# A change to a kernel

A Trainium2 kernel in Tile for eight cores. Each change is traced through the code before it is run; then its result is given, and at the end why.

## The inputs

From the reference program:

~~~python
kernel_name = 'mk_cond_resid_d2_seqx_r2_10ffca'
_drawn_inputs = setup_float32
def setup_float32(seed: int=0):
    np.random.seed(seed)
    _w = jnp.asarray
    def _rec_inputs():
        import jax
        import jax.numpy as jnp
        _rk = jax.random.key(0)
        x = -7.109e-05 + 0.9999 * jax.random.normal(jax.random.fold_in(_rk, 1), (8, 1024, 512), jnp.float32)
        _lenS = 1024 - jax.random.randint(jax.random.fold_in(_rk, 7), (8,), 0, max(1, 1024 // 4) + 1, jnp.int32)
        _lenS2 = 1024 - jax.random.randint(jax.random.fold_in(_rk, 8), (8,), 0, max(1, 1024 // 4) + 1, jnp.int32)
        cond_1024 = -0.00356592 + 0.997978 * jax.random.normal(jax.random.fold_in(_rk, 11), (8, 512), jnp.float32)
        return (x, cond_1024)
    x, cond_1024 = _rec_inputs()
    def _L0_cond_setup():
        import jax, jax.numpy as jnp
        import numpy as np
        import math
        N, T, D, H = (128, 256, 512, 512)
        key = jax.random.key(0)
        k1, k2, k3, k4 = jax.random.split(key, 4)
        x = jax.random.normal(k1, (N, T, D), dtype=jnp.float32)
        h0 = jax.random.normal(k2, (N, H), dtype=jnp.float32)
        Wx = jax.random.normal(k3, (D, H), dtype=jnp.float32) / math.sqrt(D)
        Wh = jax.random.normal(k4, (H, H), dtype=jnp.float32) / math.sqrt(H)
        b = jnp.zeros((H,), dtype=jnp.float32)
        return {'x': x, 'h0': h0, 'Wx': Wx, 'Wh': Wh, 'b': b}
    _L0_cond_all = _L0_cond_setup()
    _L0_cond_in = {k: v for k, v in _L0_cond_all.items() if k in ('Wx', 'Wh', 'b')}
    del _L0_cond_all
    def _L1_cond_setup():
        import jax, jax.numpy as jnp
        import numpy as np
        N, T, D, H = (128, 256, 512, 512)
        key = jax.random.key(0)
        k1, k2, k3, k4 = jax.random.split(key, 4)
        x = jax.random.normal(k1, (N, T, D), dtype=jnp.float32)
        h0 = jax.random.normal(k2, (N, H), dtype=jnp.float32)
        Wx = jax.random.normal(k3, (D, H), dtype=jnp.float32) / np.sqrt(D)
        Wh = jax.random.normal(k4, (H, H), dtype=jnp.float32) / np.sqrt(H)
        b = jnp.zeros((H,), dtype=jnp.float32)
        return {'x': x, 'h0': h0, 'Wx': Wx, 'Wh': Wh, 'b': b}
    _L1_cond_all = _L1_cond_setup()
    _L1_cond_in = {k: v for k, v in _L1_cond_all.items() if k in ('Wx', 'Wh', 'b')}
    del _L1_cond_all
    return {'x': x, 'cond_1024': cond_1024, 'L0_cond_Wx': _L0_cond_in['Wx'], 'L0_cond_Wh': _L0_cond_in['Wh'], 'L0_cond_b': _L0_cond_in['b'], 'L1_cond_Wx': _L1_cond_in['Wx'], 'L1_cond_Wh': _L1_cond_in['Wh'], 'L1_cond_b': _L1_cond_in['b']}
def setup_float32(seed=0):
    import zlib
    import numpy as np
    out = dict(_drawn_inputs(seed))
    spreads = {'L0_cond_b': (0.0, 0.1), 'L1_cond_b': (0.0, 0.1)}
    factors = {}
    for name, (base, spread) in spreads.items():
        noise = np.random.default_rng([zlib.crc32(name.encode()), seed]).standard_normal(out[name].shape)
        drawn = base * np.exp(spread * noise) if base else spread * noise
        out[name] = jnp.asarray(drawn.astype(out[name].dtype))
    for name, factor in factors.items():
        out[name] = (out[name] * factor).astype(out[name].dtype)
    return out
def setup_inputs():
    return {k: jnp.asarray(v).astype(jnp.bfloat16) for k, v in setup_float32(0).items()}
~~~

## The kernel

This version passes the check below.

~~~python
import concourse.bass as bass
import concourse.tile as tile
from concourse import mybir
from concourse.libnrt import PhysicalAddress, get_dma_mask_from_physical, logical_to_physical_core_id
from concourse.masks import make_identity
BF = mybir.dt.bfloat16
F32 = mybir.dt.float32
AF = mybir.ActivationFunctionType
ALU = mybir.AluOpType
ET = mybir.EngineType
T = 1024
D = 512
K = 4
L = 22
C = (T + L - 1) // L
NP = L // 2
CL = T - (C - 1) * L
WARM = (14, 13)
WARMUPS = 8
TOL = D * 2.0 ** -16
def input_shard_spec():
    return {
        "x": (("core_a", "core_b", "hbm"), None, None),
        "cond_1024": (("core_a", "core_b", "hbm"), None),
    }
def cols(j):
    return C if j < CL else C - 1
def kernel(tc, ins, outs):
    nc = tc.nc
    x = ins["x"][0]
    out = outs[0][:, :, :]
    import contextlib
    st = contextlib.ExitStack()
    with st:
        pool = st.enter_context(tc.sbuf_pool(name="sb", bufs=1))
        wpool = st.enter_context(tc.sbuf_pool(name="warm", bufs=2))
        ps_chain = st.enter_context(tc.psum_pool(name="psc", bufs=1))
        ps_xw = st.enter_context(tc.psum_pool(name="psx", bufs=2))
        ps_tr = st.enter_context(tc.psum_pool(name="pst", bufs=2))
        rows = pool.tile([2 * C, NP, D], BF, name="rows")
        xs = own = [rows[:, i] for i in range(NP)]
        own1 = pool.tile([C, D], BF, name="own1")
        wx = [pool.tile([128, K, D], BF, name=f"wx{l}") for l in range(2)]
        wh = [pool.tile([128, K, D], BF, name=f"wh{l}") for l in range(2)]
        bT = [pool.tile([128, K], BF, name=f"b{l}") for l in range(2)]
        h0T = pool.tile([128, K], BF, name="h0T")
        def load_x(engs, i, m=1):
            n = cols(2 * i)
            for jj in range(2):
                src = bass.AP(x.tensor, x.offset + (2 * i + jj) * D, [[L * D, n], [2 * D, m], [1, D]])
                engs[jj].dma_start(out=rows[jj * C:jj * C + n, i:i + m], in_=src)
        def load_w(eng, t, name, ks=range(K)):
            src = ins[name].rearrange("(k p) h -> p k h", p=128)
            ks = list(ks)
            eng.dma_start(out=t[:, ks[0]:ks[-1] + 1], in_=src[:, ks[0]:ks[-1] + 1])
        seq = [L - WARM[0] + s for s in range(WARM[0])] + list(range(L - WARM[0]))
        pairs = []
        for j in seq:
            if j // 2 not in pairs:
                pairs.append(j // 2)
        warmer = pool.tile([128, 512], BF, name="warmer")
        nc.vector.memset(warmer[:], 0.0)
        load_x([nc.sync, nc.scalar], pairs[0])
        load_w(nc.sync, wx[0], "L0_cond_Wx", [0, 1])
        load_w(nc.scalar, wx[0], "L0_cond_Wx", [2, 3])
        load_x([nc.sync, nc.sync], pairs[1])
        load_w(nc.scalar, wh[0], "L0_cond_Wh")
        with nc.allow_non_contiguous_dma(reason="bias columns"):
            nc.gpsimd.dma_start(out=bT[0][:], in_=ins["L0_cond_b"].rearrange("(k p) -> p k", p=128))
            nc.gpsimd.dma_start(out=h0T[:], in_=ins["cond_1024"][0].rearrange("(k p) -> p k", p=128))
            nc.gpsimd.dma_start(out=bT[1][:], in_=ins["L1_cond_b"].rearrange("(k p) -> p k", p=128))
        ident = pool.tile([128, 128], BF, name="ident")
        make_identity(nc, ident[:])
        nc.vector.memset(rows[:, CL // 2:NP], 0.0)
        for i, m in ((6, 2), (8, 3), (0, 4)):
            load_x([nc.sync, nc.sync], i, m)
        load_w(nc.sync, wx[1], "L1_cond_Wx")
        load_w(nc.sync, wh[1], "L1_cond_Wh")
        xT = [pool.tile([128, K, 2, C], BF, name=f"xT{i}") for i in range(NP)]
        x2T = [pool.tile([128, K, 2, C], BF, name=f"x2T{i}") for i in range(NP)]
        xw = [[pool.tile([128, K, C], F32, name=f"xw{l}_{j}") for j in range(L)] for l in range(2)]
        hT = [[pool.tile([128, K, 2, C], BF, name=f"hT{l}_{i}") for i in range(NP)] for l in range(2)]
        wend = [pool.tile([128, K, C], BF, name=f"wend{l}") for l in range(2)]
        ones = pool.tile([128, 128], BF, name="ones")
        nc.vector.memset(ones[:], 1.0)
        okl = pool.tile([128, 2], F32, name="okl")
        ok_mine = pool.tile([128, 1], F32, name="ok_mine")
        ok_all = pool.tile([128, 8, 1], F32, name="ok_all")
        ok_i = pool.tile([128, 1], mybir.dt.int32, name="ok_i")
        biasF = [pool.tile([128, K], F32, name=f"bF{l}") for l in range(2)]
        big = pool.tile([2 * C, 7, NP, D], BF, name="big")
        chain = [[ps_chain.tile([128, K, 128], F32, name=f"ch{l}{q}")[:, :, 0:C] for q in range(2)] for l in range(2)]
        for n in range(WARMUPS):
            pw = ps_xw.tile([128, 512], F32, name="pw", tag="pxw")
            nc.tensor.matmul(pw[:], lhsT=warmer[:, :128], rhs=warmer[:], start=True, stop=True)
        for l in range(2):
            for q in range(2):
                nc.tensor.matmul(chain[l][q], lhsT=warmer[:, :128], rhs=warmer[:, :K * C].rearrange("p (a b) -> p a b", a=K),
                                 start=True, stop=True, skip_group_check=True)
        for l in range(2):
            nc.vector.tensor_copy(biasF[l][:], bT[l][:])
            nc.vector.tensor_copy(wend[l][:, :, 0:1], h0T[:].unsqueeze(2))
        def transposes(i):
            pt = ps_tr.tile([128, K, 2 * C], BF, name="ptr", tag="pt")
            for m in range(K):
                nc.tensor.transpose(pt[:, m, :], xs[i][:, m * 128:(m + 1) * 128], ident[0:2 * C, 0:2 * C])
            nc.vector.tensor_copy(xT[i][:].rearrange("p k j c -> p k (j c)"), pt[:])
        def xw_unit(l, j):
            src = (xT if l == 0 else x2T)[j // 2]
            p = ps_xw.tile([128, K, 128], F32, name="pxw", tag="pxw")
            for m in range(K):
                for k in range(K):
                    nc.tensor.matmul(p[:, m, 0:C], lhsT=wx[l][:, k, m * 128:(m + 1) * 128],
                                     rhs=src[:, k, j % 2], start=(k == 0), stop=(k == K - 1))
            nc.vector.tensor_tensor(out=xw[l][j][:], in0=p[:, :, 0:C],
                                    in1=biasF[l][:].unsqueeze(2).to_broadcast([128, K, C]), op=ALU.add)
        def out_unit(i):
            p = ps_tr.tile([2 * C, D], F32, name="pout", tag="pt")
            for m in range(K):
                nc.tensor.matmul(p[:, m * 128:(m + 1) * 128], lhsT=x2T[i][:, m].rearrange("p j c -> p (j c)"), rhs=ident[:],
                                 start=True, stop=False)
                nc.tensor.matmul(p[:, m * 128:(m + 1) * 128], lhsT=hT[1][i][:, m].rearrange("p j c -> p (j c)"), rhs=ident[:],
                                 start=False, stop=True)
            nc.vector.tensor_copy(own[i][:], p[:])
        def out_half(jj, dst):
            p = ps_tr.tile([C, D], F32, name="pouth", tag="pt")
            for m in range(K):
                nc.tensor.matmul(p[:, m * 128:(m + 1) * 128], lhsT=x2T[0][:, m, jj], rhs=ident[:], start=True, stop=False)
                nc.tensor.matmul(p[:, m * 128:(m + 1) * 128], lhsT=hT[1][0][:, m, jj], rhs=ident[:], start=False, stop=True)
            nc.vector.tensor_copy(dst, p[:])
        state = {}
        def seed(l, s):
            W = WARM[l]
            q = s % 2
            if s < W:
                j = L - W + s
                nc.vector.tensor_copy(chain[l][q][:, :, 1:C], xw[l][j][:, :, 0:C - 1])
            else:
                nc.vector.tensor_copy(chain[l][q], xw[l][s - W][:])
        def step(l, s):
            W = WARM[l]
            q = s % 2
            warm = s < W
            lo = 1 if warm else 0
            if warm:
                dst = wend[l] if s == W - 1 else wpool.tile([128, K, C], BF, name=f"hw{l}", tag=f"hw{l}")
                dap = dst[:, :, lo:C]
                nxt = lambda k, a: dst[:, k, a:C]
            else:
                j = s - W
                dst = hT[l][j // 2]
                dap = dst[:, :, j % 2, :]
                nxt = lambda k, a: dst[:, k, j % 2, a:C]
            if s == 0:
                nc.scalar.activation(dap, xw[l][L - W][:, :, 0:C - 1], AF.Tanh)
            else:
                prev = state[l]
                for m in range(K):
                    for k in range(K):
                        nc.tensor.matmul(chain[l][q][:, m, lo:C], lhsT=wh[l][:, k, m * 128:(m + 1) * 128],
                                         rhs=prev(k, lo), start=False, stop=(k == K - 1), skip_group_check=True)
                nc.scalar.activation(dap, chain[l][q][:, :, lo:C], AF.Tanh)
            state[l] = nxt
        def check_layer(l):
            d = pool.tile([128, K, C - 1], F32, name=f"d{l}")
            d2 = pool.tile([128, K, C - 1], BF, name=f"dd{l}")
            eng = nc.gpsimd if l == 0 else nc.vector
            eng.tensor_tensor(out=d[:], in0=hT[l][NP - 1][:, :, 1, 0:C - 1], in1=wend[l][:, :, 1:C], op=ALU.subtract)
            eng.tensor_tensor(out=d2[:], in0=d[:], in1=d[:], op=ALU.mult)
            p = ps_tr.tile([128, C - 1], F32, name="pchk", tag="pt")
            for k in range(K):
                nc.tensor.matmul(p[:], lhsT=ones[:], rhs=d2[:, k], start=(k == 0), stop=(k == K - 1))
            le = pool.tile([128, C - 1], F32, name=f"le{l}")
            nc.vector.tensor_scalar(le[:], p[:], TOL, None, op0=ALU.is_le)
            nc.vector.tensor_reduce(out=okl[:, l:l + 1], in_=le[:], axis=mybir.AxisListType.X, op=ALU.min)
        ready = [set(), set()]
        done = [-1, -1]
        seeded = [0, 0]
        have_xT = set()
        def pos(l, s):
            return L - WARM[l] + s if s < WARM[l] else s - WARM[l]
        def seed_ahead(l):
            S = WARM[l] + L
            while done[l] >= 0 and seeded[l] + 1 < S and seeded[l] + 1 <= done[l] + 2:
                s = seeded[l] + 1
                if pos(l, s) not in ready[l]:
                    break
                seed(l, s)
                seeded[l] = s
        def make_unit(l, j):
            if j in ready[l]:
                return
            if l == 0 and j // 2 not in have_xT:
                transposes(j // 2)
                have_xT.add(j // 2)
            xw_unit(l, j)
            ready[l].add(j)
            seed_ahead(l)
        def run_step(l, s):
            assert s == 0 or seeded[l] >= s, (l, s)
            step(l, s)
            done[l] = s
            seed_ahead(l)
        def add_x2(j):
            i, jj = j // 2, j % 2
            nc.vector.tensor_tensor(out=x2T[i][:, :, jj], in0=xT[i][:, :, jj], in1=hT[0][i][:, :, jj], op=ALU.add)
        def l1_units(upto):
            for j in seq[:min(upto, L - 1) + 1]:
                make_unit(0, j)
        S1, S2 = WARM[0] + L, WARM[1] + L
        first2 = L - WARM[1]
        backlog = list(range(first2))
        l1_units(0)
        s2 = 0
        for s in range(S1):
            run_step(0, s)
            l1_units(s + (2 if s == 0 else 3))
            j = s - WARM[0]
            if j < 0:
                continue
            add_x2(j)
            if j - 1 >= first2:
                make_unit(1, j - 1)
            elif len(ready[0]) == L and backlog[0] < j:
                make_unit(1, backlog.pop(0))
            if j - 2 >= first2:
                run_step(1, s2)
                s2 += 1
        make_unit(1, L - 1)
        check_layer(0)
        for s in range(s2, S2):
            run_step(1, s)
            j = s - WARM[1]
            if j == 1:
                out_half(0, own[0][0:C])
            elif j == 2:
                out_half(1, own1[:])
            elif j >= 4 and j % 2 == 0:
                out_unit(j // 2 - 1)
            if s + 3 >= WARM[1] and s + 3 - WARM[1] in backlog:
                b = s + 3 - WARM[1]
                backlog.remove(b)
                make_unit(1, b)
        out_unit(NP - 1)
        check_layer(1)
        nc.vector.tensor_tensor(out=ok_mine[:], in0=okl[:, 0:1], in1=okl[:, 1:2], op=ALU.min)
        def out_rows(j, r):
            return bass.AP(out.tensor, out.offset + (r[0] * T + j) * D, [[L * D, cols(j)], [T * D, len(r)], [1, D]])
        def out_own(i, m, jj):
            return bass.AP(out.tensor, out.offset + (2 * i + jj) * D, [[L * D, cols(2 * i)], [2 * D, m], [1, D]])
        with tc.collective(replica_groups=[list(range(8))], shared_outs=[big[:], ok_all[:]], sems=NP + 2) as cc:
            for arm in tc.SwitchCoreId([ET.Pool, ET.SP], n=512):
                rank = arm.logical % 8
                if rank == 0:
                    cc.wait_entry_barrier(synchronizes=[big[:]])
                    inc = 0
                    for r in range(1, 8):
                        src = logical_to_physical_core_id(arm.logical + r, arm.node_id_4)
                        mask = get_dma_mask_from_physical(src, arm.pa.phys)
                        inc += bin(mask).count("1")
                    nc.sync.dma_start(out=out_own(0, 1, 0), in_=rows[0:C, 0:1])
                    nc.sync.dma_start(out=out_own(0, 1, 1), in_=own1[:].unsqueeze(1))
                    for jj in range(2):
                        src = big[jj * C:(jj + 1) * C, :, 0, :]
                        cc.wait_inc(cc.sems[NP * jj], inc, acquire=[src])
                        nc.sync.dma_start(out=out_rows(jj, range(1, 8)), in_=src)
                    for i0, m in ((1, 2), (3, 3), (6, 2), (8, 2), (10, 1)):
                        for i in range(i0, i0 + m):
                            n = cols(2 * i)
                            if m == 1:
                                for jj in range(2):
                                    nc.sync.dma_start(out=out_own(i, 1, jj), in_=rows[jj * C:jj * C + n, i:i + 1])
                            cc.wait_inc(cc.sems[i], inc, acquire=[big[:, :, i, :]])
                            for jj in range(2):
                                nc.sync.dma_start(out=out_rows(2 * i + jj, range(1, 8)), in_=big[jj * C:jj * C + n, :, i, :])
                        if m > 1:
                            for jj in range(2):
                                nc.sync.dma_start(out=out_own(i0, m, jj), in_=rows[jj * C:jj * C + n, i0:i0 + m])
                else:
                    dst = logical_to_physical_core_id(arm.logical - rank, arm.node_id_4)
                    pa = PhysicalAddress.from_phys(dst, arm.node_id_4)
                    mask = get_dma_mask_from_physical(arm.pa.phys, dst)
                    for jj in range(2):
                        cc.remote_dma(big[jj * C:(jj + 1) * C, rank - 1, 0, :], own[0][0:C] if jj == 0 else own1[:],
                                      remote_sem=cc.sems[NP * jj], pid=pa.pnc, routing_id=pa.rid, dma_engine_mask=mask)
                    for i in range(1, NP):
                        cc.remote_dma(big[:, rank - 1, i, :], own[i][:], remote_sem=cc.sems[i], pid=pa.pnc,
                                      routing_id=pa.rid, dma_engine_mask=mask)
            inc = cc.remote_dma_broadcast_einops(ok_all[:], ok_mine[:], remote_sem=cc.sems[NP + 1], repeat="R p f -> S p R f")
            cc.wait_inc(cc.sems[NP + 1], inc, acquire=[ok_all[:]])
        okm = pool.tile([128, 1], F32, name="okm")
        nc.vector.tensor_reduce(out=okm[:], in_=ok_all[:, :, 0], axis=mybir.AxisListType.X, op=ALU.min)
        nc.vector.tensor_copy(ok_i[:], okm[:])
        ok = nc.values_load(ok_i[0:1, 0:1], min_val=0, max_val=1)
        with tc.If(ok == 0):
            hb = [pool.tile([128, K], BF, name=f"hb{n}") for n in range(2)]
            pre = pool.tile([128, K], F32, name="pre")
            fb = pool.tile([2 * C, 8, D], BF, name="fb")
            for l in range(2):
                if l == 1:
                    for j in range(L):
                        add_x2(j)
                        xw_unit(1, j)
                nc.vector.tensor_copy(hb[0][:], h0T[:])
                with tc.For_i(0, C, 1) as c:
                    for j in range(L):
                        p = ps_tr.tile([128, K], F32, name="pseq", tag="pt")
                        for m in range(K):
                            for k in range(K):
                                nc.tensor.matmul(p[:, m:m + 1], lhsT=wh[l][:, k, m * 128:(m + 1) * 128],
                                                 rhs=hb[j % 2][:, k:k + 1], start=(k == 0), stop=(k == K - 1))
                        nc.vector.tensor_tensor(out=pre[:].unsqueeze(2), in0=p[:].unsqueeze(2),
                                                in1=xw[l][j][:, :, bass.ds(c, 1)], op=ALU.add)
                        nc.scalar.activation(hb[1 - j % 2][:], pre[:], AF.Tanh)
                        nc.vector.tensor_copy(hT[l][j // 2][:, :, j % 2, bass.ds(c, 1)], hb[1 - j % 2][:].unsqueeze(2))
            for i in range(NP):
                out_unit(i)
                with tc.collective(replica_groups=[list(range(8))], shared_outs=[fb[:]], sems=1) as cf:
                    inc = cf.remote_dma_broadcast_einops(fb[:], own[i][:], remote_sem=cf.sems[0], repeat="R p f -> S p R f")
                    cf.wait_inc(cf.sems[0], inc, acquire=[fb[:]])
                for jj in range(2):
                    nc.sync.dma_start(out=out_rows(2 * i + jj, range(8)), in_=fb[jj * C:jj * C + cols(2 * i)])
~~~

## The check

Each version is built for the chip and then run in the instruction-level simulator with its race detector on. The run must end, and the outputs must be finite and agree with the reference within bounds. A version can fail by a data race, a semaphore race, a deadlock, NaN or inf, wrong values, a read of memory that it has not written, or a refusal by the build. The simulator fills memory that was never written with NaN and refuses most reads of bytes that still belong to an earlier tile. Tile gives a tile its slot at its first write; tiles of one tag take their slots in the order in which the code first writes them, while other ready work may be reordered; a deadlock over slots is found when the kernel is built.

## Change 1, to the kernel above

~~~diff
--- before.py
+++ after.py
@@ -16,7 +16,7 @@
 NP = L // 2
 CL = T - (C - 1) * L
 WARM = (14, 13)
-WARMUPS = 8
+WARMUPS = 6
 TOL = D * 2.0 ** -16
 def input_shard_spec():
     return {
@@ -39,7 +39,7 @@
         ps_tr = st.enter_context(tc.psum_pool(name="pst", bufs=2))
         rows = pool.tile([2 * C, NP, D], BF, name="rows")
         xs = own = [rows[:, i] for i in range(NP)]
-        own1 = pool.tile([C, D], BF, name="own1")
+        own1 = [pool.tile([C, D], BF, name=f"own1_{i}") for i in range(2)]
         wx = [pool.tile([128, K, D], BF, name=f"wx{l}") for l in range(2)]
         wh = [pool.tile([128, K, D], BF, name=f"wh{l}") for l in range(2)]
         bT = [pool.tile([128, K], BF, name=f"b{l}") for l in range(2)]
@@ -59,7 +59,12 @@
             if j // 2 not in pairs:
                 pairs.append(j // 2)
         warmer = pool.tile([128, 512], BF, name="warmer")
+        ident = pool.tile([128, 128], BF, name="ident")
+        ones = pool.tile([128, 128], BF, name="ones")
         nc.vector.memset(warmer[:], 0.0)
+        nc.vector.memset(rows[:, CL // 2:NP], 0.0)
+        nc.vector.memset(ones[:], 1.0)
+        make_identity(nc, ident[:])
         load_x([nc.sync, nc.scalar], pairs[0])
         load_w(nc.sync, wx[0], "L0_cond_Wx", [0, 1])
         load_w(nc.scalar, wx[0], "L0_cond_Wx", [2, 3])
@@ -69,10 +74,7 @@
             nc.gpsimd.dma_start(out=bT[0][:], in_=ins["L0_cond_b"].rearrange("(k p) -> p k", p=128))
             nc.gpsimd.dma_start(out=h0T[:], in_=ins["cond_1024"][0].rearrange("(k p) -> p k", p=128))
             nc.gpsimd.dma_start(out=bT[1][:], in_=ins["L1_cond_b"].rearrange("(k p) -> p k", p=128))
-        ident = pool.tile([128, 128], BF, name="ident")
-        make_identity(nc, ident[:])
-        nc.vector.memset(rows[:, CL // 2:NP], 0.0)
-        for i, m in ((6, 2), (8, 3), (0, 4)):
+        for i, m in ((6, 1), (7, 1), (8, 3), (0, 4)):
             load_x([nc.sync, nc.sync], i, m)
         load_w(nc.sync, wx[1], "L1_cond_Wx")
         load_w(nc.sync, wh[1], "L1_cond_Wh")
@@ -81,30 +83,25 @@
         xw = [[pool.tile([128, K, C], F32, name=f"xw{l}_{j}") for j in range(L)] for l in range(2)]
         hT = [[pool.tile([128, K, 2, C], BF, name=f"hT{l}_{i}") for i in range(NP)] for l in range(2)]
         wend = [pool.tile([128, K, C], BF, name=f"wend{l}") for l in range(2)]
-        ones = pool.tile([128, 128], BF, name="ones")
-        nc.vector.memset(ones[:], 1.0)
         okl = pool.tile([128, 2], F32, name="okl")
         ok_mine = pool.tile([128, 1], F32, name="ok_mine")
         ok_all = pool.tile([128, 8, 1], F32, name="ok_all")
         ok_i = pool.tile([128, 1], mybir.dt.int32, name="ok_i")
-        biasF = [pool.tile([128, K], F32, name=f"bF{l}") for l in range(2)]
         big = pool.tile([2 * C, 7, NP, D], BF, name="big")
         chain = [[ps_chain.tile([128, K, 128], F32, name=f"ch{l}{q}")[:, :, 0:C] for q in range(2)] for l in range(2)]
-        for n in range(WARMUPS):
-            pw = ps_xw.tile([128, 512], F32, name="pw", tag="pxw")
-            nc.tensor.matmul(pw[:], lhsT=warmer[:, :128], rhs=warmer[:], start=True, stop=True)
-        for l in range(2):
-            for q in range(2):
-                nc.tensor.matmul(chain[l][q], lhsT=warmer[:, :128], rhs=warmer[:, :K * C].rearrange("p (a b) -> p a b", a=K),
-                                 start=True, stop=True, skip_group_check=True)
-        for l in range(2):
-            nc.vector.tensor_copy(biasF[l][:], bT[l][:])
-            nc.vector.tensor_copy(wend[l][:, :, 0:1], h0T[:].unsqueeze(2))
-        def transposes(i):
-            pt = ps_tr.tile([128, K, 2 * C], BF, name="ptr", tag="pt")
-            for m in range(K):
+        def busy(n):
+            for _ in range(n):
+                pw = ps_xw.tile([128, 512], F32, name="pw", tag="pxw")
+                nc.tensor.matmul(pw[:], lhsT=warmer[:, :128], rhs=warmer[:], start=True, stop=True)
+        pts = {}
+        def transposes(i, half):
+            if half == 0:
+                pts[i] = ps_tr.tile([128, K, 2 * C], BF, name="ptr", tag="pt")
+            pt = pts[i]
+            for m in (2 * half, 2 * half + 1):
                 nc.tensor.transpose(pt[:, m, :], xs[i][:, m * 128:(m + 1) * 128], ident[0:2 * C, 0:2 * C])
-            nc.vector.tensor_copy(xT[i][:].rearrange("p k j c -> p k (j c)"), pt[:])
+            if half == 1:
+                nc.vector.tensor_copy(xT[i][:].rearrange("p k j c -> p k (j c)"), pt[:])
         def xw_unit(l, j):
             src = (xT if l == 0 else x2T)[j // 2]
             p = ps_xw.tile([128, K, 128], F32, name="pxw", tag="pxw")
@@ -113,21 +110,21 @@
                     nc.tensor.matmul(p[:, m, 0:C], lhsT=wx[l][:, k, m * 128:(m + 1) * 128],
                                      rhs=src[:, k, j % 2], start=(k == 0), stop=(k == K - 1))
             nc.vector.tensor_tensor(out=xw[l][j][:], in0=p[:, :, 0:C],
-                                    in1=biasF[l][:].unsqueeze(2).to_broadcast([128, K, C]), op=ALU.add)
-        def out_unit(i):
-            p = ps_tr.tile([2 * C, D], F32, name="pout", tag="pt")
+                                    in1=bT[l][:].unsqueeze(2).to_broadcast([128, K, C]), op=ALU.add)
+        def out_x(i, jj=None):
+            p = ps_tr.tile([128, D], F32, name="pout", tag="pt")
+            p = p[0:2 * C] if jj is None else p[0:C]
             for m in range(K):
-                nc.tensor.matmul(p[:, m * 128:(m + 1) * 128], lhsT=x2T[i][:, m].rearrange("p j c -> p (j c)"), rhs=ident[:],
-                                 start=True, stop=False)
-                nc.tensor.matmul(p[:, m * 128:(m + 1) * 128], lhsT=hT[1][i][:, m].rearrange("p j c -> p (j c)"), rhs=ident[:],
-                                 start=False, stop=True)
-            nc.vector.tensor_copy(own[i][:], p[:])
-        def out_half(jj, dst):
-            p = ps_tr.tile([C, D], F32, name="pouth", tag="pt")
+                lhsT = x2T[i][:, m].rearrange("p j c -> p (j c)") if jj is None else x2T[i][:, m, jj]
+                nc.tensor.matmul(p[:, m * 128:(m + 1) * 128], lhsT=lhsT, rhs=ident[:], start=(m == 0), stop=False,
+                                 skip_group_check=True)
+            return p
+        def out_h(p, i, dst, jj=None):
             for m in range(K):
-                nc.tensor.matmul(p[:, m * 128:(m + 1) * 128], lhsT=x2T[0][:, m, jj], rhs=ident[:], start=True, stop=False)
-                nc.tensor.matmul(p[:, m * 128:(m + 1) * 128], lhsT=hT[1][0][:, m, jj], rhs=ident[:], start=False, stop=True)
-            nc.vector.tensor_copy(dst, p[:])
+                lhsT = hT[1][i][:, m].rearrange("p j c -> p (j c)") if jj is None else hT[1][i][:, m, jj]
+                nc.tensor.matmul(p[:, m * 128:(m + 1) * 128], lhsT=lhsT, rhs=ident[:], start=False, stop=(m == K - 1),
+                                 skip_group_check=True)
+            nc.vector.tensor_copy(dst, p)
         state = {}
         def seed(l, s):
             W = WARM[l]
@@ -173,82 +170,93 @@
             le = pool.tile([128, C - 1], F32, name=f"le{l}")
             nc.vector.tensor_scalar(le[:], p[:], TOL, None, op0=ALU.is_le)
             nc.vector.tensor_reduce(out=okl[:, l:l + 1], in_=le[:], axis=mybir.AxisListType.X, op=ALU.min)
-        ready = [set(), set()]
-        done = [-1, -1]
-        seeded = [0, 0]
-        have_xT = set()
         def pos(l, s):
             return L - WARM[l] + s if s < WARM[l] else s - WARM[l]
-        def seed_ahead(l):
-            S = WARM[l] + L
-            while done[l] >= 0 and seeded[l] + 1 < S and seeded[l] + 1 <= done[l] + 2:
-                s = seeded[l] + 1
-                if pos(l, s) not in ready[l]:
-                    break
-                seed(l, s)
-                seeded[l] = s
-        def make_unit(l, j):
-            if j in ready[l]:
-                return
-            if l == 0 and j // 2 not in have_xT:
-                transposes(j // 2)
-                have_xT.add(j // 2)
-            xw_unit(l, j)
-            ready[l].add(j)
-            seed_ahead(l)
-        def run_step(l, s):
-            assert s == 0 or seeded[l] >= s, (l, s)
-            step(l, s)
-            done[l] = s
-            seed_ahead(l)
         def add_x2(j):
             i, jj = j // 2, j % 2
             nc.vector.tensor_tensor(out=x2T[i][:, :, jj], in0=xT[i][:, :, jj], in1=hT[0][i][:, :, jj], op=ALU.add)
-        def l1_units(upto):
-            for j in seq[:min(upto, L - 1) + 1]:
-                make_unit(0, j)
         S1, S2 = WARM[0] + L, WARM[1] + L
         first2 = L - WARM[1]
-        backlog = list(range(first2))
-        l1_units(0)
-        s2 = 0
-        for s in range(S1):
-            run_step(0, s)
-            l1_units(s + (2 if s == 0 else 3))
-            j = s - WARM[0]
-            if j < 0:
-                continue
-            add_x2(j)
-            if j - 1 >= first2:
-                make_unit(1, j - 1)
-            elif len(ready[0]) == L and backlog[0] < j:
-                make_unit(1, backlog.pop(0))
-            if j - 2 >= first2:
-                run_step(1, s2)
-                s2 += 1
-        make_unit(1, L - 1)
-        check_layer(0)
-        for s in range(s2, S2):
-            run_step(1, s)
-            j = s - WARM[1]
-            if j == 1:
-                out_half(0, own[0][0:C])
-            elif j == 2:
-                out_half(1, own1[:])
-            elif j >= 4 and j % 2 == 0:
-                out_unit(j // 2 - 1)
-            if s + 3 >= WARM[1] and s + 3 - WARM[1] in backlog:
-                b = s + 3 - WARM[1]
-                backlog.remove(b)
-                make_unit(1, b)
-        out_unit(NP - 1)
-        check_layer(1)
-        nc.vector.tensor_tensor(out=ok_mine[:], in0=okl[:, 0:1], in1=okl[:, 1:2], op=ALU.min)
+        with tc.manual_schedule(engines={ET.PE, ET.Activation, ET.DVE}):
+            busy(WARMUPS)
+            transposes(pairs[0], 0)
+            transposes(pairs[0], 1)
+            for l in range(2):
+                for q in range(2):
+                    nc.tensor.matmul(chain[l][q], lhsT=warmer[:, :128], start=True, stop=True, skip_group_check=True,
+                                     rhs=warmer[:, :K * C].rearrange("p (a b) -> p a b", a=K))
+            busy(1)
+            xw_unit(0, seq[0])
+            step(0, 0)
+            xw_unit(0, seq[1])
+            seed(0, 1)
+            transposes(pairs[1], 0)
+            transposes(pairs[1], 1)
+            busy(1)
+            xw_unit(0, seq[2])
+            seed(0, 2)
+            s2 = 0
+            backlog = 0
+            for s in range(1, S1):
+                j = s - WARM[0]
+                step(0, s)
+                if s + 2 < L:
+                    xw_unit(0, seq[s + 2])
+                if j - 1 >= first2:
+                    xw_unit(1, j - 1)
+                elif s + 2 >= L:
+                    xw_unit(1, backlog)
+                    backlog += 1
+                if j >= 0:
+                    add_x2(j)
+                if j - 1 > first2:
+                    seed(1, j - 1 - first2)
+                if s + 2 < S1:
+                    seed(0, s + 2)
+                if s == 1:
+                    transposes(pairs[2], 0)
+                    transposes(pairs[2], 1)
+                elif (s + 4) // 2 < NP:
+                    transposes(pairs[(s + 4) // 2], s % 2)
+                if s == 4:
+                    for l in range(2):
+                        nc.vector.tensor_copy(wend[l][:, :, 0:1], h0T[:].unsqueeze(2))
+                if j - 2 >= first2:
+                    step(1, s2)
+                    s2 += 1
+            xw_unit(1, L - 1)
+            step(1, s2)
+            seed(1, s2 + 1)
+            seed(1, s2 + 2)
+            xw_unit(1, backlog)
+            backlog += 1
+            check_layer(0)
+            po = {}
+            for s in range(s2 + 1, S2):
+                j = s - WARM[1]
+                step(1, s)
+                if backlog < first2 and (j <= 0 or j >= 5):
+                    xw_unit(1, backlog)
+                    backlog += 1
+                if s + 2 < S2:
+                    seed(1, s + 2)
+                if 1 <= j <= 4:
+                    i, jj = (j - 1) // 2, (j - 1) % 2
+                    out_h(po.pop(j - 1), i, own[i][0:C] if jj == 0 else own1[i][:], jj)
+                elif j >= 6 and j % 2 == 0:
+                    out_h(po.pop(j - 2), j // 2 - 1, own[j // 2 - 1])
+                if 0 <= j <= 3:
+                    po[j] = out_x(j // 2, j % 2)
+                elif j >= 5 and j % 2 == 1:
+                    po[j - 1] = out_x(j // 2)
+            out_h(po.pop(L - 2), NP - 1, own[NP - 1])
+            check_layer(1)
+            nc.vector.tensor_tensor(out=ok_mine[:], in0=okl[:, 0:1], in1=okl[:, 1:2], op=ALU.min)
         def out_rows(j, r):
             return bass.AP(out.tensor, out.offset + (r[0] * T + j) * D, [[L * D, cols(j)], [T * D, len(r)], [1, D]])
         def out_own(i, m, jj):
             return bass.AP(out.tensor, out.offset + (2 * i + jj) * D, [[L * D, cols(2 * i)], [2 * D, m], [1, D]])
-        with tc.collective(replica_groups=[list(range(8))], shared_outs=[big[:], ok_all[:]], sems=NP + 2) as cc:
+        with tc.collective(replica_groups=[list(range(8))], shared_outs=[big[:], ok_all[:]], sems=NP + 3) as cc:
             for arm in tc.SwitchCoreId([ET.Pool, ET.SP], n=512):
                 rank = arm.logical % 8
                 if rank == 0:
@@ -258,13 +266,14 @@
                         src = logical_to_physical_core_id(arm.logical + r, arm.node_id_4)
                         mask = get_dma_mask_from_physical(src, arm.pa.phys)
                         inc += bin(mask).count("1")
-                    nc.sync.dma_start(out=out_own(0, 1, 0), in_=rows[0:C, 0:1])
-                    nc.sync.dma_start(out=out_own(0, 1, 1), in_=own1[:].unsqueeze(1))
-                    for jj in range(2):
-                        src = big[jj * C:(jj + 1) * C, :, 0, :]
-                        cc.wait_inc(cc.sems[NP * jj], inc, acquire=[src])
-                        nc.sync.dma_start(out=out_rows(jj, range(1, 8)), in_=src)
-                    for i0, m in ((1, 2), (3, 3), (6, 2), (8, 2), (10, 1)):
+                    for i in range(2):
+                        nc.sync.dma_start(out=out_own(i, 1, 0), in_=rows[0:C, i:i + 1])
+                        nc.sync.dma_start(out=out_own(i, 1, 1), in_=own1[i][:].unsqueeze(1))
+                        for jj in range(2):
+                            src = big[jj * C:(jj + 1) * C, :, i, :]
+                            cc.wait_inc(cc.sems[i + NP * jj], inc, acquire=[src])
+                            nc.sync.dma_start(out=out_rows(2 * i + jj, range(1, 8)), in_=src)
+                    for i0, m in ((2, 2), (4, 2), (6, 2), (8, 2), (10, 1)):
                         for i in range(i0, i0 + m):
                             n = cols(2 * i)
                             if m == 1:
@@ -280,14 +289,15 @@
                     dst = logical_to_physical_core_id(arm.logical - rank, arm.node_id_4)
                     pa = PhysicalAddress.from_phys(dst, arm.node_id_4)
                     mask = get_dma_mask_from_physical(arm.pa.phys, dst)
-                    for jj in range(2):
-                        cc.remote_dma(big[jj * C:(jj + 1) * C, rank - 1, 0, :], own[0][0:C] if jj == 0 else own1[:],
-                                      remote_sem=cc.sems[NP * jj], pid=pa.pnc, routing_id=pa.rid, dma_engine_mask=mask)
-                    for i in range(1, NP):
-                        cc.remote_dma(big[:, rank - 1, i, :], own[i][:], remote_sem=cc.sems[i], pid=pa.pnc,
+                    for i in range(2):
+                        for jj in range(2):
+                            cc.remote_dma(big[jj * C:(jj + 1) * C, rank - 1, i, :], own[i][0:C] if jj == 0 else own1[i][:],
+                                          remote_sem=cc.sems[i + NP * jj], pid=pa.pnc, routing_id=pa.rid, dma_engine_mask=mask)
+                    for i in range(2, NP):
+                        cc.remote_dma(big[:, rank - 1, i, :], own[i], remote_sem=cc.sems[i], pid=pa.pnc,
                                       routing_id=pa.rid, dma_engine_mask=mask)
-            inc = cc.remote_dma_broadcast_einops(ok_all[:], ok_mine[:], remote_sem=cc.sems[NP + 1], repeat="R p f -> S p R f")
-            cc.wait_inc(cc.sems[NP + 1], inc, acquire=[ok_all[:]])
+            inc = cc.remote_dma_broadcast_einops(ok_all[:], ok_mine[:], remote_sem=cc.sems[NP + 2], repeat="R p f -> S p R f")
+            cc.wait_inc(cc.sems[NP + 2], inc, acquire=[ok_all[:]])
         okm = pool.tile([128, 1], F32, name="okm")
         nc.vector.tensor_reduce(out=okm[:], in_=ok_all[:, :, 0], axis=mybir.AxisListType.X, op=ALU.min)
         nc.vector.tensor_copy(ok_i[:], okm[:])
@@ -314,9 +324,9 @@
                         nc.scalar.activation(hb[1 - j % 2][:], pre[:], AF.Tanh)
                         nc.vector.tensor_copy(hT[l][j // 2][:, :, j % 2, bass.ds(c, 1)], hb[1 - j % 2][:].unsqueeze(2))
             for i in range(NP):
-                out_unit(i)
+                out_h(out_x(i), i, own[i])
                 with tc.collective(replica_groups=[list(range(8))], shared_outs=[fb[:]], sems=1) as cf:
-                    inc = cf.remote_dma_broadcast_einops(fb[:], own[i][:], remote_sem=cf.sems[0], repeat="R p f -> S p R f")
+                    inc = cf.remote_dma_broadcast_einops(fb[:], own[i], remote_sem=cf.sems[0], repeat="R p f -> S p R f")
                     cf.wait_inc(cf.sems[0], inc, acquire=[fb[:]])
                 for jj in range(2):
                     nc.sync.dma_start(out=out_rows(2 * i + jj, range(8)), in_=fb[jj * C:jj * C + cols(2 * i)])
~~~

### Trace

1. The hunks in order.
- `WARMUPS` goes from 8 to 6.
- `own1` becomes two `[47,512]` tiles.
- `ident`, `ones` and the memset of `rows` move ahead of the loads, and the load `(6,2)` splits into two.
- `biasF` goes, and `xw_unit` adds bf16 `bT[l]`.
- `transposes` is cut into halves that share one `pt` tile. `out_unit` and `out_half` become `out_x` plus `out_h`, also on tag `pt`.
- The `ready`/`seeded` bookkeeping is replaced by a fixed sequence inside `tc.manual_schedule` over PE, Activation and DVE.
- Pair 1 is also sent in halves, `sems=NP + 3`, and the output groups become `(2,2),(4,2),(6,2),(8,2),(10,1)`.
- The fallback calls `out_h(out_x(i), i, own[i])`.

2. Constants: C = 47, CL = 12, NP = 11, and 2C = 94. `seq` is 8..21 followed by 0..7, so `pairs` is 4..10 followed by 0..3. S1 = 36, S2 = 35 and first2 = 9.

3. Early moves. `nc.vector.memset(rows[:, CL // 2:NP], 0.0)` covers pairs 6 to 10 and now precedes every load. The loads of those pairs overlap it, so Tile orders them after it, and partition row 46 of each half stays zero because `cols` gives 46. Pairs 4 and 5 lie outside the memset and have 47 rows each. `ident` is written before the first transpose, and `ones` before `check_layer`.

4. Does each `xT` exist before its unit? Before the loop, pairs[0] and pairs[1] are transposed and units seq[0], seq[1], seq[2] need indices 0, 0, 1. Trip s=1 uses seq[3], index 1, then transposes pairs[2]. Trip s=2 uses seq[4], index 2, then does half 0 of pairs[3]; s=3 does half 1, and s=4 uses index 3. The last unit, at s=19, uses seq[21], index 10, whose halves ran at s=16 and 17. At s=18, `(s + 4) // 2` is 11, so no transpose runs. The copy to `xT` occurs only at half 1, after all four blocks of `pt` were written.

5. Layer 0 seeds. `seed(0, 1)` and `seed(0, 2)` precede the loop, and trip s issues `seed(0, s + 2)` after `step(0, s)`. The same bank `chain[0][s % 2]` was read by that step's activation, so the ordering is a tracked dependency. The xw tile for s+2 is seq[s+2] while s+2 < 22, made earlier in the same trip; beyond that the positions 8..21 are old ones. At s=12, `seed(0, 14)` takes `xw[0][0]`, which is seq[14]. The last seed is 35.

6. Column 0 of `wend` is read first by `step(0, 14)` through `prev(k, 0)`. Its copy from `h0T` is in trip s=4, on DVE before seed 14's step. `wend[1]` is read at `step(1, 13)`, later still.

7. Layer 1 inputs. At s=20..23 the `elif` makes units 0..3; `add_x2` has then finished j=0..5 at least. At s=24, j=10, unit 9 follows `add_x2(9)` of s=23. Trip s=25, j=11, makes unit 10, `seed(1, 1)` (xw 10) and `step(1, 0)` (xw 9). Trip s=35, j=21, makes unit 20, `seed(1, 11)` and `step(1, 10)`. After the loop come unit 21, `step(1, 11)`, `seed(1, 12)` with xw 21, and `seed(1, 13)` with `xw[1][0]`. Each seed n follows step n-2, which freed its bank.

8. Does the backlog arrive in time in the second loop? Unit 4 is made before it. s=12 (j=-1) makes unit 5 and seeds 14 with xw 1; s=13 makes unit 6. Trips j=1..4 make none, and seeds 16, 17, 18, 19 use xw 3, 4, 5, 6. Trip j=5 makes unit 7 before seed 20 reads xw 7; j=6 makes unit 8 before seed 21 reads it. The next is xw 9, long made, and nothing is missing.

9. Could the changed accumulation keep stale PSUM? `out_x` has `start=(m == 0)`, the rest `start=False`. The Trainium skill's PSUM page states that a first_mm matmul clears the bits of the whole 2 KiB bank on the quadrants written. The tile is exactly one bank, and all four m write the same 94 (or 47) partitions. Blocks m=1..3 therefore find clear bits and overwrite, and `out_h` finds set bits and adds. Nothing else starts in that bank while it is open, since another tile has another bank. The suspicion closes on `start=(m == 0)`.

10. Slots of tag `pt` (two). During the first loop at most one transpose tile is half written. `check_layer(0)` runs with nothing open. Trip j=0 opens po[0]; j=1 closes it and opens po[1]; j=4 closes po[3] and opens none; j=5 opens po[4] and j=6 closes it. Trip j=21 opens po[20], closed by `out_h(po.pop(L - 2), ...)`, before `check_layer(1)`. `pxw` tiles are each drained by the vector add that directly follows, and `pw` tiles have no reader. The written sequence is itself a serial execution that never exceeds the slots, so fixing the three engines to it creates no cycle. `check_layer(0)` sends subtractions to GpSimd, which waits only on finished `hT[0]` and `wend[0]`.

11. Data readiness of `out_h`: at j=1 it reads `hT[1][0][:, m, 0]`, written on the previous trip; at j=6 it reads pair 2, columns 4 and 5. `x2T` was completed by s=35. Writing `rows` as `own` follows the transposes that read x there.

12. Operand check. `xw_unit` adds an fp32 PSUM input and a bf16 SBUF input into fp32 SBUF. The vector page has stream elements converted to fp32, and only one input is in PSUM. bf16 to fp32 is exact, so values match the old `biasF`. `bT` is loaded by DMA before use.

13. Semaphores: `cc.sems[i + NP * jj]` gives 0, 11, 1, 12; pairs 2..10 use their own index, and `ok_all` uses 13. With NP + 3 = 14 the largest index is legal and none is shared. Sender and waiter use the same expressions. `out_own(i, 1, 1)` reads `own1[i]`, written by `out_h` at j=2 and j=4. Group (4,2) has 47 columns for both pairs and (6,2) has 46, so `n` matches.

14. Space: one more `own1` adds 1 KiB, small, and PSUM remains 4 + 2 + 2 banks. In the fallback `out_h` writes the whole of `own[i]`, including upper halves of pairs 0 and 1.

15. Forecast: no fault found. The riskiest new access is the split accumulation held across trips, closed by the single `start=(m == 0)` per bank; after it, seeds 20 and 21, whose units come just before them. What remains is the unseen behaviour of `manual_schedule`. The version should pass.

Verdict before the run: it passes the check (chance of passing: 86 in 100).

### Result

The version passed the check.

## Why change 1 passed

A near version read memory that it had not written, or went out of bounds:

~~~text
concourse.bass_interp.WorkerFailure: Worker process crashed during simulation: 1 (exit code 1), 2 (exit code 1), 3 (exit code 1), 4 (exit code 1), 5 (exit code 1), 6 (exit code 1), 7 (exit code 1), 8 (exit code 1)
Worker 1 raised RuntimeError: Attempt to read data for sbuf tensor xw1_7_200 (id: 70) accessed memory that's uninitialized
(The other workers' errors are in this exception's `raised`, and on stderr.)
~~~

From that version to this one:

~~~diff
--- before.py
+++ after.py
@@ -236,4 +236,7 @@
                 j = s - WARM[1]
                 step(1, s)
+                if backlog < first2 and (j <= 0 or j >= 5):
+                    xw_unit(1, backlog)
+                    backlog += 1
                 if s + 2 < S2:
                     seed(1, s + 2)
@@ -247,7 +250,4 @@
                 elif j >= 5 and j % 2 == 1:
                     po[j - 1] = out_x(j // 2)
-                if backlog < first2 and (j <= 0 or j >= 5):
-                    xw_unit(1, backlog)
-                    backlog += 1
             out_h(po.pop(L - 2), NP - 1, own[NP - 1])
             check_layer(1)
~~~

The removed scheduling code guarded readiness: `seed_ahead` stopped at `if pos(l, s) not in ready[l]`, and `run_step` asserted `seeded[l] >= s`. The fixed sequence has no such guard, so the order of the printed lines alone must put each `xw_unit(1, b)` before the `seed` that copies `xw[1][b]`.

The place that the near version got wrong is the second loop, which steps layer 1 alone; the first loop too makes a unit and seeds from it in one trip, as with `xw_unit(0, seq[s + 2])` and `seed(0, s + 2)`. Unit 4 is made before it, with `backlog` then 5. At s=12 and s=13 units 5 and 6 are made; j=1 to 4 makes none, while seeds 16 to 19 use xw 3 to 6. At j=5 (s=18) `seed(1, s + 2)` is seed 20, which copies `xw[1][7]`, and unit 7 is made in that same trip. Only the position of `if backlog < first2 and (j <= 0 or j >= 5):` above the seed keeps it right; j=6 repeats this with unit 8 and seed 21.

The near version had that block at the end of the trip. Its message names `xw1_7` as uninitialized, exactly the tile that seed 20 reads there. The rule is the simulator's: most reads of memory not yet written are refused, and, as the message shows, this one was. A dependency on an earlier writer cannot help when the write comes later in the code.

On a chip. No chip run of this version is shown, and a pass in the simulator leaves that open.

The trace in hindsight. The forecast was right. Step 8 decided it: "Trip j=5 makes unit 7 before seed 20 reads xw 7" is the very order whose reversal fails in the near version with `xw1_7`. The recount agrees: `backlog` is 5 on entry, 7 after s=13, and 9 after j=6. Step 15 also named seeds 20 and 21. Step 10 rested on `manual_schedule`, whose code is not printed; the result settles that this order builds and runs in the simulator. The split accumulation of step 9 passed there too. The branch under `tc.If(ok == 0)`, spoken of in step 14, is not shown by the result to have run.

To carry over. When a readiness-driven schedule is replaced by a fixed sequence, list for each consumer the trip and the place within the trip where its tile is produced, above all where producer and consumer fall in the same trip.
